# A change to a kernel

A Trainium2 kernel in raw Bass. Each change is traced through the code before it is run; then its result is given, and at the end why.

## The inputs

From the reference program:

~~~python
kernel_name = 'mk_gnn_resnorm_d2_gnn_r8_237d4e'
~~~

The reference program's inputs, by name, type and shape:

~~~text
x: float32 [6250, 128]
src: int32 [100000]
dst: int32 [100000]
edge_attr_3: float32 [100000, 3]
edge_weight: float32 [100000]
L0_gnn_W_lin: float32 [128, 128]
L0_gnn_Wf1: float32 [50, 128]
L0_gnn_bf1: float32 [128]
L0_gnn_Wf2: float32 [128, 128]
L0_gnn_bf2: float32 [128]
L0_gnn_Wm1: float32 [128, 128]
L0_gnn_bm1: float32 [128]
L0_gnn_Wm2: float32 [128, 128]
L0_gnn_bm2: float32 [128]
L1_gnn_W_up0: float32 [32, 32]
L1_gnn_W_up1: float32 [32, 32]
L1_gnn_mlp_w0: float32 [8, 64]
L1_gnn_mlp_b0: float32 [64]
L1_gnn_mlp_w1: float32 [64, 64]
L1_gnn_mlp_b1: float32 [64]
L1_gnn_mlp_w2: float32 [64, 128]
L1_gnn_mlp_b2: float32 [128]
L1_gnn_W_out0: float32 [64, 32]
L1_gnn_W_out1: float32 [64, 32]
~~~

## The kernel

This version passes the check below. Parts that the changes do not touch are left out, as marked.

~~~python
from contextlib import ExitStack
import math
import numpy as np
import concourse.bass as bass
from concourse import mybir
F32 = mybir.dt.float32
BF16 = mybir.dt.bfloat16
I32 = mybir.dt.int32
I16 = mybir.dt.int16
ALU = mybir.AluOpType
ACT = mybir.ActivationFunctionType
AXES = mybir.AxisListType
P = 128
HALF_CHUNKS = 4
HALF = HALF_CHUNKS * P
SLOTS = 4
PAIR = 2 * HALF
WINDOW = 128
UNIT_TILES = 4
WIDE = 4
FEATURE_LOADS = 4
LN_EPS = 1e-5
EXP_CAP = 40.0
RADIAL, CUTOFF = 50, 5.0
BESSEL = 8
MUL = 32
HIDDEN = 64
AVG_DEGREE = 16.0
SPREAD = 64
ROWS = RADIAL + BESSEL
FAR = 8.0
def padded_edges(edges):
    return -(-edges // (SLOTS * HALF)) * SLOTS * HALF
def pad_receiver(nodes):
    return -(-nodes // P) * P
class Counter:
    def __init__(self, eng=None, it=0):
        self.eng, self.it, self.known = eng, it, {}
    def value(self, scale, offset):
        if self.eng is None:
            return offset
        if (scale, offset) not in self.known:
            self.known[scale, offset] = self.eng.snap(self.it * scale + offset)
        return self.known[scale, offset]
class Half:
    def __init__(self, rel, count, counter=None):
        self.rel, self.count, self.counter = rel, count, counter or Counter()
        self.slot, self.pair_slot, self.parity = rel % SLOTS, rel // 2 % 2, rel % 2
    def real(self):
        return self.counter.eng is not None or 0 <= self.rel < self.count
    def before(self, k):
        return Half(self.rel - k, self.count, self.counter)
    def number(self, scale=1, plus=0):
        return self.counter.value(SLOTS * scale, self.rel * scale + plus)
    def upto(self, back=0):
        return self.counter.value(SLOTS, self.rel + 1 - back)
    def pair_upto(self, back=0):
        return self.counter.value(SLOTS // 2, self.rel // 2 + 1 - back)
    def pair(self):
        return self.counter.value(SLOTS // 2, self.rel // 2)
    def uses(self, scale, back=0):
        return self.counter.value(scale, (self.rel // SLOTS + 1 - back) * scale)
def wait(eng, sem, value):
    if not isinstance(value, int) or value > 0:
        eng.wait_ge(sem, value)
def all_halves(iterations, step, behind):
    count = iterations * SLOTS
    for n in range(count + behind):
        step(Half(n, count))
def for_halves(eng, iterations, step, behind):
    count = iterations * SLOTS
    peeled = min(2, iterations)
    for n in range(peeled * SLOTS):
        step(Half(n, count))
    if iterations > peeled:
        with eng.Fori(peeled, iterations) as it:
            counter = Counter(eng, it)
            for s in range(SLOTS):
                step(Half(s, count, counter))
    for n in range(count, count + behind):
        step(Half(n, count))
class Unit:
    def __init__(self, rel, tiles, rows, counter=None):
        self.rel, self.tiles, self.rows, self.counter = rel, tiles, rows, counter or Counter()
        self.slot, self.wide_slot = rel % 2, rel % WIDE
        self.cols = tiles * P if rows == P else rows
    def upto(self, back=0):
        return self.counter.value(WIDE, self.rel + 1 - back)
    def uses(self, scale):
        return self.counter.value(scale, (self.rel // WIDE + 1) * scale)
    def tile(self, scale=1, plus=0):
        return self.counter.value(WIDE * UNIT_TILES * scale, self.rel * UNIT_TILES * scale + plus)
def fixed_unit(number, nodes):
    if number < 0 or number * UNIT_TILES * P >= nodes:
        return None
    left = nodes - number * UNIT_TILES * P
    tiles = min(UNIT_TILES, -(-left // P))
    assert tiles == 1 or left >= tiles * P
    return Unit(number, tiles, min(P, left))
# ... lines 100 to 112 left out
def each_unit(eng, nodes, step):
    def own(back):
        if back(0) is not None:
            step(back(0))
    for_units(eng, nodes, own, 0)
def complete_after(edges, nodes, halves):
    whole = nodes // (UNIT_TILES * P)
    ends = [edges / HALF * math.sqrt((u + 1) * UNIT_TILES * P / nodes) for u in range(whole)]
    return [min(2 * math.ceil((e + 1.5) / 2), halves) for e in ends] + [halves]
def build(nc, x, src, dst, edge_attr, edge_weight, W_lin, Wf1, bf1, Wf2, bf2, Wm1, bm1, Wm2, bm2,
# ... lines 123 to 127 left out
    chunks = halves * HALF_CHUNKS
    pairs = halves // 2
    pair_chunks = PAIR // P
    tiles = -(-nodes // P)
# ... lines 132 to 138 left out
    all_windows = width // WINDOW
    assert chans == P and pairs <= P and all_windows % 2 == 0
    def sb(name, shape, dt=F32):
        return ctx.enter_context(nc.sbuf_tensor(name, shape, dt))
    def sem(name):
        return ctx.enter_context(nc.semaphore(name))
    def sems(name, n):
        return [sem(f"{name}{i}") for i in range(n)]
    h_dram = nc.dram_tensor("h_table", (nodes, P), F32).ap()
    v_dram = nc.dram_tensor("up_table", (nodes, P), F32).ap()
    near_dram = nc.dram_tensor("near_lengths", (halves, HALF), F32).ap()
    emb_dram = nc.dram_tensor("radial_embedding", (pairs, 2 * BESSEL, HALF), F32).ap()
# ... lines 151 to 177 left out
    neg_centers = sb("neg_centers", [P, 1])
    dst_f = sb("dst_f", [pairs, PAIR])
    fits_row = sb("fits_row", [pairs, 1])
    sorted_flag = sb("sorted_flag", [1, 1], I32)
    senders = sb("senders", [P, pairs, pair_chunks], I32)
    dstT = sb("dstT", [P, pairs, pair_chunks])
    relT = sb("relT", [P, pairs, pair_chunks])
    dirT = sb("dirT", [P, pairs, pair_chunks, 3])
    bases = sb("bases", [1, halves], I32)
    wt_space = sb("wt_space", [P, PAIR])
    wt_rows = wt_space[0:pairs, :]
    all_chunks = pairs * pair_chunks
    attr = scratch[0:pairs, 0:3 * PAIR]
    squares = scratch[:, 3 * PAIR:3 * PAIR + 3 * all_chunks]
    norm = wt_space[:, 0:all_chunks]
# ... lines 193 to 196 left out
    hid = sb("hid", [P, 2, HALF])
    src_i = sb("src_i", [pairs, PAIR], I32)
    dst_i = sb("dst_i", [pairs, PAIR], I32)
    msg = sb("msg", [P, 2, HALF_CHUNKS, 2 * P + MUL])
    dots = sb("dots", [P, 2, HALF_CHUNKS, 3, MUL])
# ... lines 202 to 206 left out
    msg_flat = msg[:, :, :, :].rearrange("p a b c -> p (a b c)")
    src_f, rel2 = msg_flat[0:pairs, 0:PAIR], msg_flat[0:pairs, PAIR:2 * PAIR]
    rel_f = rel2.rearrange("g (a b) -> g a b", b=HALF)
    def rows_of(like):
        return like[0:pairs, :, :].rearrange("p a b -> p (a b)")
    fits, beyond = rows_of(soft), rows_of(hid)
    unit_in = sb("unit_in", [P, WIDE, UNIT_TILES, P])
# ... lines 214 to 222 left out
    bank = [ctx.enter_context(nc.psum_tensor(f"bank{i}", [P, HALF], F32)) for i in range(8)]
# ... lines 224 to 249 left out
    def unit_sems(phase):
        by_dma = {k: sems(f"{phase}_{k}", WIDE) for k in ("loaded", "stored")}
        return by_dma | {k: sem(f"{phase}_{k}") for k in
                         ("normed", "turned", "copied", "product", "ready")}
    def dense_sems(phase):
        return {k: sem(f"{phase}_{k}") for k in
                ("first", "capped", "soft_e", "soft_l", "hidden", "second", "stats", "moments",
                 "log", "inverse", "saved", "normed", "turned", "copied", "product")}
    def norm_sems(phase):
        return {k: sem(f"{phase}_{k}") for k in
                ("second", "stats", "moments", "log", "inverse", "saved")}
# ... lines 261 to 264 left out
    def edge_sems(layer):
        by_dma = {"r_in": sems(f"L{layer}_r_in", 2), "landed": sems(f"L{layer}_landed", SLOTS)}
        own = (("squared", "basis", "capped", "exped", "logged", "soft"),
               ("act1", "filt2", "act2", "dots", "scaled", "dot", "ways"))[layer]
        return by_dma | {k: sem(f"L{layer}_{k}") for k in
                         ("filt1", "filt", "msg", "window", "added") + own}
    L0, L1 = edge_sems(0), edge_sems(1)
    every = [{k: sems(f"every{n}_{k}", 2) for k in ("onehot", "window", "added")} for n in range(2)]
    def stores_of(slot):
        return 16 * (1 + last_unit // WIDE + (slot <= last_unit % WIDE))
    def early_at(n):
        return next((u for u in early if complete[u.rel] == n), None)
    def row_tile(u, t):
        return x_sb[0:u.rows, u.rel * UNIT_TILES + t, :]
    def unit_cols(u):
        return slice(u.rel * UNIT_TILES * P, u.rel * UNIT_TILES * P + u.cols)
    def table_rows(u):
        first = u.rel * UNIT_TILES * P
        return sums[0:u.rows, 1, first:first + u.tiles * P].rearrange("p (t c) -> p t c", c=P)
    block = ctx.enter_context(nc.Block())
    def at(start, size):
        return slice(start, start + size) if isinstance(start, int) else bass.ds(start, size)
    def by_chunk(tile_T, h):
        columns = tile_T[:, :, :].rearrange("p a b -> p (a b)")
        return columns[:, at(h.number(HALF_CHUNKS), HALF_CHUNKS)]
# ... lines 290 to 297 left out
        def constant(ins):
            made[0] += 1
            ins.then_inc(s_const, 1)
            pool.wait_ge(s_const, made[0])
# ... lines 302 to 328 left out
        def table_stored(sm):
            for s in range(WIDE):
                pool.wait_ge(sm["stored"][s], stores_of(s))
        def gather(sm, table):
            for n in range(halves):
                if n >= SLOTS:
                    pool.wait_ge(sm["msg"], n - SLOTS + 1)
                for j in range(HALF_CHUNKS):
                    chunk = n * HALF_CHUNKS + j
                    pick = senders[:, chunk // pair_chunks,
                                   chunk % pair_chunks:chunk % pair_chunks + 1]
                    pool.indirect_dma_start(sent[:, n % SLOTS, j, :], None, table,
                                            bass.IndirectOffsetOnAxis(pick, 0))\
                        .then_inc(sm["landed"][n % SLOTS], 16)
# ... lines 343 to 348 left out
    def _(sp):
        sp.dma_start(src_i[:], src.rearrange("(g e) -> g e", e=PAIR)).then_inc(d_rows[0], 16)
        sp.dma_start(W_lin_sb[:], W_lin).then_inc(d_wlin, 16)
        def store_table(sm, table, u):
            wait(sp, sm["ready"], u.upto())
            rows = table[at(u.tile(P), u.cols), :]
            sp.dma_start(rows.rearrange("(t p) c -> p t c", p=u.rows),
                         rows_out[u.wide_slot][0:u.rows, 0:u.tiles, :])\
                .then_inc(sm["stored"][u.wide_slot], 16)
        def load_and_store(back):
            u, b = back(0), back(4)
            if u is not None:
                wait(sp, table0["turned"], u.upto(WIDE))
                rows = x[at(u.tile(P), u.cols), :]
                sp.dma_start(unit_in[0:u.rows, u.wide_slot, 0:u.tiles, :],
                             rows.rearrange("(t p) c -> p t c", p=u.rows))\
                    .then_inc(table0["loaded"][u.wide_slot], 16)
            if b is not None:
                store_table(table0, h_dram, b)
# ... lines 368 to 379 left out
        def load_features(piece):
            n = whole // FEATURE_LOADS
            some = slice(piece * n, (piece + 1) * n)
            rows = x[some.start * P:some.stop * P, :].rearrange("(t p) c -> p t c", p=P)
            sp.dma_start(x_sb[:, some, :], rows).then_inc(d_x, 16)
            if piece == 0 and nodes % P:
                sp.dma_start(x_sb[0:nodes % P, whole, :], x[whole * P:nodes, :]).then_inc(d_x, 16)
# ... lines 387 to 434 left out
        def load_embedding(h):
            if h.parity:
                return
            g = h.pair_slot
            wait(sp, L1["filt1"], h.pair_upto(2))
            sp.dma_start(emb_in[:, g, :],
                         emb_dram[at(h.pair(), 1), :, :].rearrange("a k e -> (a k) e"))\
                .then_inc(L1["r_in"][g], 16)
        def store_units(some, ready, table, rows_of_unit, sem):
            for u in some:
                sp.wait_ge(ready, u.rel + 1)
                rows = table[unit_cols(u), :]
                sp.dma_start(rows.rearrange("(t p) c -> p t c", p=u.rows), rows_of_unit(u))\
                    .then_inc(sem, 16)
        def out_rows(u):
            return x_sb[0:u.rows, u.rel * UNIT_TILES:u.rel * UNIT_TILES + u.tiles, :]
# ... lines 451 to 486 left out
        def number_windows():
            for q in range(2):
                a.activation(numbers[q], iota[:, :], ACT.Copy).then_inc(s_numbers, 1)
        act.wait_ge(s_const, 9)
        number_windows()
        def unit_soft_log(sm, u):
            wait(act, sm["capped"], u.upto())
            tile_ = unit_soft[u.slot][:, 0:u.cols]
            a.activation(tile_, tile_, ACT.Exp).then_inc(sm["soft_e"], 1)
            wait(act, sm["soft_e"], u.upto())
            a.activation(tile_, tile_, ACT.Ln, scale=0.5, bias=half_const[:, :])\
                .then_inc(sm["soft_l"], 1)
        def root(sm, u):
            rows, q = slice(0, u.rows), slice(0, u.tiles)
            wait(act, sm["moments"], u.upto())
            a.activation(inverse[rows, u.rel, q], mean_var[rows, u.rel, q, 1], ACT.Ln,
                         bias=eps[rows, :]).then_inc(sm["log"], 1)
            wait(act, sm["log"], u.upto())
            a.activation(inverse[rows, u.rel, q], inverse[rows, u.rel, q], ACT.Exp, scale=-0.5)\
                .then_inc(sm["inverse"], 1)
        def all_roots(sm):
            act.wait_ge(sm["moments"], len(units))
            a.activation(inverse_all[:, :, :], mean_var[:, :, :, 1], ACT.Ln, bias=eps[:, :])\
                .then_inc(sm["log"], 1)
            act.wait_ge(sm["log"], 1)
            a.activation(inverse_all[:, :, :], inverse_all[:, :, :], ACT.Exp, scale=-0.5)\
                .then_inc(sm["inverse"], 1)
        def make_basis(h):
            g = h.pair_slot
            used = slice(0, SPREAD + ROWS)
            rows = basis[used, g, :]
            wait(act, L0["r_in"][g], h.uses(64))
            a.activation(rows, rows, ACT.Square, bias=neg_centers[used, :])\
                .then_inc(L0["squared"], 1)
            wait(act, L0["squared"], h.pair_upto())
            a.activation(rows, rows, ACT.Exp, scale=exp_scale[used, :], bias=exp_bias[used, :])\
                .then_inc(L0["basis"], 1)
        def soft_log(sm, parity, n, cols_n, use):
            wait(act, sm["capped"], use)
            tile_ = soft[:, parity, 0:cols_n]
            a.activation(tile_, tile_, ACT.Exp).then_inc(sm[n[0]], 1)
            wait(act, sm[n[0]], use)
            a.activation(tile_, tile_, ACT.Ln, scale=0.5, bias=half_const[:, :])\
                .then_inc(sm[n[1]], 1)
# ... lines 531 to 582 left out
    def _(pe):
# ... lines 584 to 588 left out
        def turn_rows(rows):
            if turns[0] >= 2:
                pe.wait_ge(s_turned, turns[0] - 1)
            for j, r in enumerate(rows):
                last = t_.transpose(quads[6 + turns[0] % 2][:, j, 0:pairs], r,
                                    ident[0:pairs, 0:pairs])
            last.then_inc(s_turn, 1)
            turns[0] += 1
        def turn_all(tile_rows):
            for j in range(0, pair_chunks, 4):
                turn_rows([tile_rows[:, (j + i) * P:(j + i + 1) * P] for i in range(4)])
# ... lines 600 to 602 left out
        def turn_unit(sm, u):
            if sm is table0:
                wait(pe, sm["loaded"][u.wide_slot], u.uses(16))
            else:
                wait(pe, sm["normed"], u.upto())
            wait(pe, sm["copied"], u.upto(2))
            for t in range(u.tiles):
                last = t_.transpose(bank[u.slot][:, t * P:t * P + u.rows],
                                    unit_in[0:u.rows, u.wide_slot, t, :], ident[0:u.rows, 0:u.rows])
            last.then_inc(sm["turned"], 1)
        def product_unit(sm, u, weight):
            wait(pe, sm["copied"], u.upto())
            wait(pe, sm["ready"], u.upto(2))
            for t in range(u.tiles):
                last = t_.matmul(quads[2 + u.slot][0:u.rows, t, :],
                                 unit_T[:, u.slot, t * P:t * P + u.rows], weight[:],
                                 start=True, stop=True)
            last.then_inc(sm["product"], 1)
        def tables(sm, weight):
            def step(back):
                if back(0) is not None:
                    turn_unit(sm, back(0))
                if back(1) is not None:
                    product_unit(sm, back(1), weight)
            for_units(pe, nodes, step, 1)
# ... lines 628 to 638 left out
        pe.wait_ge(s_turned, 12)
        t_.matmul(bank[6][0:1, 0:1], fits_row[:], ones[0:pairs, :], start=True, stop=True)\
            .then_inc(s_flag, 1)
        def products(out_bank, n_tiles, rows, lhs, weight, which):
            for j in range(n_tiles):
                t_.matmul(out_bank[0:rows, j, :], lhs(j), weight, start=(j == 0), stop=False,
                          skip_group_check=True)
            return t_.matmul(out_bank[0:rows, 0:n_tiles, :], ones_bf[:, 0:rows],
                             bias3[:, which:which + 1, :].broadcast_to([3, n_tiles, P]),
                             start=False, stop=True, skip_group_check=True)
        def window_sums(sm, h, outputs):
            p = h.parity
            wait(pe, sm["msg"], h.upto())
            b = h.before(2)
            wait(pe, sm["added"], b.upto())
            ps = winps[p][:, :].rearrange("p (k n) -> p k n", n=WINDOW)
            for k in range(outputs):
                for j in range(HALF_CHUNKS):
                    last = t_.matmul(ps[:, k, :], msg[:, p, j, k * P:(k + 1) * P],
                                     onehot[:, p, j, :], start=(j == 0),
                                     stop=(j == HALF_CHUNKS - 1))
            last.then_inc(sm["window"], 1)
# ... lines 661 to 676 left out
        def after(h, k):
            return Half(h.rel + k, h.count, h.counter)
# ... lines 679 to 692 left out
        def filter0(h):
            p = h.parity
            b = h.before(1)
            wait(pe, L0["msg"], b.upto())
            wait(pe, L0["soft"], h.upto())
            products(filtB[0], HALF_CHUNKS, P, lambda j: hid[:, p, j * P:(j + 1) * P],
                     Wf2_sb[:], 0).then_inc(L0["filt"], 1)
        def hidden1(h):
            g = h.pair_slot
            wait(pe, L1["r_in"][g], h.uses(16))
            b = h.before(2)
            wait(pe, L1["act1"], b.pair_upto())
            t_.matmul(bank[0][:, :], w0_sb[:], emb_in[:, g, :], start=True, stop=True)\
                .then_inc(L1["filt1"], 1)
        def second1(h):
            g = h.pair_slot
            wait(pe, L1["act1"], h.pair_upto())
            b = h.before(2)
            wait(pe, L1["act2"], b.pair_upto())
            t_.matmul(bank[1][:, :], w1_sb[:], h1[:, g, :], start=True, stop=True)\
                .then_inc(L1["filt2"], 1)
        def filter1(h):
            p, g = h.parity, h.pair_slot
            b = h.before(2)
            wait(pe, L1["msg"], b.upto())
            wait(pe, L1["act2"], h.pair_upto())
            rows = slice(p * HIDDEN, (p + 1) * HIDDEN)
            products(filtB[p], HALF_CHUNKS, P, lambda j: h2[rows, g, j * P:(j + 1) * P],
                     w2_sb[rows, :], 2).then_inc(L1["filt"], 1)
        def first_unit(sm, u, out_bank):
            wait(pe, L0["added"], complete[u.rel] if sm is dense0 else halves)
            t_.matmul(out_bank[:, 0:u.cols], Wm1_sb[:], sums[:, 0, unit_cols(u)],
                      start=True, stop=True).then_inc(sm["first"], 1)
        def add_features(out_quads, u):
            return t_.matmul(out_quads[0:u.rows, 0:u.tiles, :], ident[0:u.rows, 0:u.rows],
                             x_sb[0:u.rows, u.rel * UNIT_TILES:u.rel * UNIT_TILES + u.tiles, :],
                             start=False, stop=True, skip_group_check=True)
        def second_unit(sm, u, out_quads):
            wait(pe, sm["hidden"], u.upto())
            pe.wait_ge(d_x, 16 * (FEATURE_LOADS + bool(nodes % P)))
            products(out_quads, u.tiles, u.rows,
                     lambda t: unit_hid[u.slot][:, t * P:t * P + u.rows], Wm2_sb[:], 1)
            add_features(out_quads, u).then_inc(sm["second"], 1)
        def turn_new(sm, u, out_bank):
            wait(pe, sm["normed"], u.upto())
            for t in range(u.tiles):
                last = t_.transpose(out_bank[:, t * P:t * P + u.rows], row_tile(u, t),
                                    ident[0:u.rows, 0:u.rows])
            last.then_inc(sm["turned"], 1)
        def up_unit(sm, u, out_quads):
            wait(pe, sm["copied"], u.upto())
            pe.wait_ge(d_up, 16 * 18)
            for t in range(u.tiles):
                last = t_.matmul(out_quads[0:u.rows, t, :],
                                 unit_T[:, u.slot, t * P:t * P + u.rows], W_up_sb[:],
                                 start=True, stop=True)
            last.then_inc(sm["product"], 1)
        def layer0(h):
            if h.parity == 0 and h.real():
                hidden0(h)
            b = h.before(5)
            if b.real():
                window_sums(L0, b, 1)
            b = h.before(3)
            if b.real():
                filter0(b)
            u = early_at(h.rel - 7)
            if u is not None:
                wait(pe, s_rows, u.upto(1))
                first_unit(dense0, u, bank[3])
            u = early_at(h.rel - 9)
            if u is not None:
                second_unit(dense0, u, quads[3])
            u = early_at(h.rel - 11)
            if u is not None and u is not early[-1]:
                turn_new(dense0, u, bank[3])
            u = early_at(h.rel - 12)
            if u is not None and u is not early[-1]:
                up_unit(dense0, u, quads[3])
        def finish0():
            a, b, c = early[-1], late[0], late[1]
            first_unit(dense0, b, bank[0])
            first_unit(dense0, c, bank[1])
            turn_new(dense0, a, bank[3])
            second_unit(dense0, b, quads[6])
            second_unit(dense0, c, quads[7])
            up_unit(dense0, a, quads[3])
            turn_new(dense0, b, bank[0])
            turn_new(dense0, c, bank[1])
            up_unit(dense0, b, quads[6])
            up_unit(dense0, c, quads[7])
        def units_any():
            for u in units:
                first_unit(dense0_any, u, bank[0])
                second_unit(dense0_any, u, quads[6])
                wait(pe, dense0_any["saved"], u.upto())
            for u in units:
                turn_new(dense0_any, u, bank[0])
                up_unit(dense0_any, u, quads[6])
                wait(pe, s_rows, u.upto())
        def output_unit(sm, u, out_quads):
            wait(pe, L1["added"], complete[u.rel] if sm is dense1 else halves)
            pe.wait_ge(s_weights, 2)
            for t in range(u.tiles):
                first = (u.rel * UNIT_TILES + t) * P
                for k, w in enumerate((W_outA, W_outB)):
                    t_.matmul(out_quads[0:u.rows, t, :], sums[:, k, first:first + u.rows], w[:],
                              start=(t == k == 0), stop=False, skip_group_check=True)
            add_features(out_quads, u).then_inc(sm["second"], 1)
        def outputs_any():
            for u in units:
                output_unit(dense1_any, u, quads[6])
                wait(pe, dense1_any["saved"], u.upto())
        def layer1(h):
            if h.parity == 0 and h.real():
                hidden1(h)
            b = h.before(1)
            if h.parity == 1 and b.real():
                second1(b)
            b = h.before(3)
            if b.real():
                filter1(b)
            b = h.before(5)
            if b.real():
                window_sums(L1, b, 2)
            u = early_at(h.rel - 6)
            if u is not None:
                wait(pe, s_done, u.upto(2))
                output_unit(dense1, u, quads[6 + u.slot])
        def layer0_any(h):
            if h.parity == 0:
                hidden0(h)
            filter0(h)
            every_window(L0, every[0], h, 1)
        def layer1_any(h):
            if h.parity == 0:
                hidden1(h)
                second1(h)
            filter1(h)
            every_window(L1, every[1], h, 2)
        def tables_read(sm):
            pe.wait_ge(sm["ready"], last_unit + 1)
        tables_read(table0)
        pe.wait_ge(d_weights, 16 * 5)
        pe.wait_ge(d_bparts, 48)
        pe.wait_ge(s_flag, 2)
        flag = pe.value_load(sorted_flag[0:1, 0:1], min_val=0, max_val=1)
        with pe.If(flag):
            all_halves(iterations, layer0, 6)
            finish0()
        with pe.Else():
            for_halves(pe, iterations, layer0_any, 0)
            units_any()
        flag = pe.value_load(sorted_flag[0:1, 0:1], min_val=0, max_val=1)
        with pe.If(flag):
            all_halves(iterations, layer1, 5)
            wait(pe, s_done, len(early))
            for u in late:
                output_unit(dense1, u, quads[6 + u.slot])
        with pe.Else():
            for_halves(pe, iterations, layer1_any, 0)
            outputs_any()
    @block.vector
    def _(dve):
        v = nc.vector
        steps = [0]
        def then(ins):
            steps[0] += 1
            ins.then_inc(s_own, 1)
            dve.wait_ge(s_own, steps[0])
        turned = [0]
        def copy_turn(tile_T):
            for j in (0, 4):
                turned[0] += 1
                dve.wait_ge(s_turn, turned[0])
                v.tensor_copy(tile_T[:, :, j:j + 4].rearrange("p g j -> p j g"),
                              quads[6 + (turned[0] - 1) % 2][:, :, 0:pairs]).then_inc(s_turned, 1)
        for w_sb in (w0_sb, w1_sb, W_up_sb, W_outA, W_outB):
            last = v.memset(w_sb[:], 0.0)
        last.then_inc(s_blocks, 1)
        dve.wait_ge(d_rows[0], 16)
        v.tensor_copy(src_f, src_i[:]).then_inc(s_dve, 1)
        dve.wait_ge(d_rows[1], 16)
        v.tensor_copy(dst_f[:], dst_i[:]).then_inc(s_dve, 1)
        copy_turn(senders)
        dve.wait_ge(s_dve, 2)
        d3 = dst_f[:, :].rearrange("g (a b) -> g a b", b=HALF)
        v.tensor_tensor(rel_f, d3, d3[:, :, 0:1].broadcast_to([pairs, 2, HALF]),
                        ALU.subtract).then_inc(s_dve, 1)
        dve.wait_ge(d_rows[2], 16)
        then(v.tensor_scalar(beyond, wt_rows, 1.0, FAR, ALU.is_gt, ALU.mult))
        v.scalar_tensor_tensor(out=wt_rows, in0=wt_rows, scalar=0.0, in1=beyond, op0=ALU.max,
                               op1=ALU.add).then_inc(s_near, 1)
        then(v.tensor_scalar(fits, rel2, 0.0, None, ALU.is_ge))
        then(v.scalar_tensor_tensor(out=fits, in0=rel2, scalar=float(WINDOW), in1=fits,
                                    op0=ALU.is_lt, op1=ALU.mult))
        then(v.scalar_tensor_tensor(out=fits, in0=dst_f[:], scalar=float(nodes), in1=fits,
                                    op0=ALU.is_ge, op1=ALU.max))
        then(v.memset(sums[:, 0, :], 0.0))
        then(v.memset(mean_var[:, :, :, :], 1.0))
        dve.wait_ge(s_const, 9)
        delta = np.float32(CUTOFF) / np.float32(RADIAL - 1)
        number = neg_centers
        pair_no = is_radial
        then(v.tensor_scalar(pair_no[:], number[:], 0.0, None, ALU.add))
        then(v.tensor_scalar(pair_no[SPREAD:P, :], number[SPREAD:P, :], float(SPREAD), None,
                             ALU.add))
        then(v.tensor_scalar(lowest[:], pair_no[:], float(complete[0] // 2),
                             float(UNIT_TILES * P), ALU.is_ge, ALU.mult))
        for u in early[1:]:
            then(v.tensor_scalar(is_bessel[:], pair_no[:], float(complete[u.rel] // 2),
                                 float(UNIT_TILES * P), ALU.is_ge, ALU.mult))
            then(v.tensor_tensor(lowest[:], lowest[:], is_bessel[:], ALU.add))
        then(v.scalar_tensor_tensor(out=fits, in0=dst_f[:], scalar=lowest[0:pairs, :], in1=fits,
                                    op0=ALU.is_ge, op1=ALU.mult))
        v.tensor_reduce(fits_row[:], fits, AXES.X, ALU.min).then_inc(s_fits, 1)
        then(v.tensor_scalar(is_radial[:], number[:], float(RADIAL), None, ALU.is_lt))
        then(v.tensor_scalar(is_bessel[:], number[:], float(RADIAL), None, ALU.is_ge))
        then(v.tensor_scalar(exp_bias[:], number[:], -float(RADIAL), -1.0 / (BESSEL - 1), ALU.add,
                             ALU.mult))
        then(v.tensor_tensor(exp_bias[:], exp_bias[:], is_bessel[:], ALU.mult))
        then(v.scalar_tensor_tensor(out=number[:], in0=number[:], scalar=-float(delta),
                                    in1=is_radial[:], op0=ALU.mult, op1=ALU.mult))
        then(v.tensor_tensor(neg_centers[:], number[:], exp_bias[:], ALU.add))
        then(v.tensor_scalar(exp_bias[:], is_bessel[:], 0.5 * math.log(BESSEL), None, ALU.mult))
        then(v.tensor_scalar(exp_scale[:], is_radial[:], -float(1.0 / (2.0 * delta * delta)), None,
                             ALU.mult))
        then(v.scalar_tensor_tensor(out=exp_scale[:], in0=is_bessel[:],
                                    scalar=-0.5 * (BESSEL - 1) ** 2, in1=exp_scale[:],
                                    op0=ALU.mult, op1=ALU.add))
        dve.wait_ge(d_bias, 16 * 9)
        then(v.tensor_scalar(bf1_s, bf1_c, -math.log(2.0), None, ALU.add))
        then(v.tensor_scalar(bm1_s, bm1_c, -math.log(2.0), None, ALU.add))
        b_all = brow[:, :, :].rearrange("a b c -> a (b c)")
        r_all = brest[:, :, :].rearrange("a b c -> a (b c)")
        then(v.tensor_copy(bparts[:, 0, :], b_all))
        then(v.tensor_tensor(r_all, b_all, bparts[:, 0, :], ALU.subtract))
        then(v.tensor_copy(bparts[:, 1, :], r_all))
        then(v.tensor_tensor(r_all, r_all, bparts[:, 1, :], ALU.subtract))
        v.tensor_copy(bparts[:, 2, :], r_all).then_inc(s_weights, 1)
        copy_turn(dstT)
        for c in range(3):
            copy_turn(dirT[:, :, :, c])
        copy_turn(relT)
        dve.wait_ge(s_flag, 1)
        v.tensor_scalar(sorted_flag[:], bank[6][0:1, 0:1], pairs - 0.5, None, ALU.is_ge)\
            .then_inc(s_flag, 1)
        def one_hots(h, sm):
            p = h.parity
            b = h.before(2)
            wait(dve, sm["window"], b.upto())
            v.tensor_tensor(onehot[:, p],
                            by_chunk(relT, h).rearrange("p (j a) -> p j a", a=1)
                            .broadcast_to([P, HALF_CHUNKS, WINDOW]),
                            numbers[p].rearrange("p (a n) -> p a n", a=1)
                            .broadcast_to([P, HALF_CHUNKS, WINDOW]), ALU.is_equal)
        def add_window(sm, h, outputs, base):
            ps = winps[h.parity][:, :].rearrange("p (k n) -> p k n", n=WINDOW)
            wait(dve, sm["window"], h.upto())
            b = h.before(1)
            wait(dve, sm["added"], b.upto())
            here = sums[:, 0:outputs, at(base, WINDOW)]
            v.tensor_tensor(here, here, ps[:, 0:outputs, :], ALU.add).then_inc(sm["added"], 1)
        def cap0(h):
            p = h.parity
            b = h.before(2)
            wait(dve, L0["soft"], b.upto())
            wait(dve, L0["filt1"], h.upto())
            v.tensor_scalar(soft[:, p, :], filtA[h.slot][:, :], bf1_c, EXP_CAP, ALU.add, ALU.min)\
                .then_inc(L0["capped"], 1)
        def soft0(h):
            p = h.parity
            b = h.before(2)
            wait(dve, L0["filt"], b.upto())
            wait(dve, L0["logged"], h.upto())
            v.scalar_tensor_tensor(out=hid[:, p, :], in0=filtA[h.slot][:, :], scalar=bf1_s,
                                   in1=soft[:, p, :], op0=ALU.add, op1=ALU.max)\
                .then_inc(L0["soft"], 1)
        def msg0(h):
            p = h.parity
            wait(dve, L0["filt"], h.upto())
            wait(dve, L0["landed"][h.slot], h.uses(64))
            b = h.before(2)
            wait(dve, L0["window"], b.upto())
            v.tensor_tensor(msg[:, p, :, 0:P], filtB[0], sent[:, h.slot], ALU.mult)\
                .then_inc(L0["msg"], 1)
        def msg1(h):
            p = h.parity
            filt = filtB[p].rearrange("p j (i m) -> p j i m", m=MUL)
            rows = sent[:, h.slot]
            vec = rows[:, :, MUL:].rearrange("p j (c m) -> p j c m", m=MUL)
            cube = [P, HALF_CHUNKS, 3, MUL]
            dirs = ways[p].rearrange("p j (c m) -> p j c m", m=1).broadcast_to(cube)
            v.tensor_copy(ways[p], dirT[:, :, :, :].rearrange("p a b c -> p (a b) c")
                          [:, at(h.number(HALF_CHUNKS), HALF_CHUNKS), :])\
                .then_inc(L1["ways"], 1)
            wait(dve, L1["ways"], h.upto())
            wait(dve, L1["landed"][h.slot], h.uses(64))
            v.tensor_tensor(dots[:, p], vec, dirs, ALU.mult).then_inc(L1["dots"], 1)
            wait(dve, L1["filt"], h.upto())
            b = h.before(2)
            wait(dve, L1["window"], b.upto())
            scaled = msg[:, p, :, :].rearrange("p j (q m) -> p j q m", m=MUL)[:, :, 0:9:8, :]
            v.tensor_tensor(scaled, filt[:, :, 0:2, :],
                            rows[:, :, 0:MUL].rearrange("p j (a m) -> p j a m", a=1)
                            .broadcast_to([P, HALF_CHUNKS, 2, MUL]), ALU.mult)\
                .then_inc(L1["scaled"], 1)
            wait(dve, L1["dots"], h.upto())
            v.tensor_reduce(dot[:, p], dots[:, p].rearrange("p j c m -> p j m c"), AXES.X, ALU.add)\
                .then_inc(L1["dot"], 1)
            v.tensor_tensor(msg[:, p, :, MUL:P].rearrange("p j (c m) -> p j c m", m=MUL), vec,
                            filt[:, :, 2:3, :].broadcast_to(cube), ALU.mult)
            wait(dve, L1["scaled"], h.upto())
            v.tensor_tensor(msg[:, p, :, P + MUL:2 * P].rearrange("p j (c m) -> p j c m", m=MUL),
                            msg[:, p, :, 2 * P:].rearrange("p j (a m) -> p j a m", a=1)
                            .broadcast_to(cube), dirs, ALU.mult)
            wait(dve, L1["dot"], h.upto())
            v.tensor_tensor(msg[:, p, :, P:P + MUL], filt[:, :, 3, :], dot[:, p], ALU.mult)\
                .then_inc(L1["msg"], 1)
        def loop_layer(step, lag):
            def load_bases(first, n):
                if n <= 0:
                    return []
                _, values = nc.values_load_multi_w_load_instructions(
                    bases[0:1, at(first, n)], engines=[mybir.EngineType.DVE], min_val=0,
                    max_val=width - WINDOW, skip_runtime_bounds_check_because="receivers are nodes")
                return values
            count = iterations * SLOTS
            for first in range(-lag, count, SLOTS):
                values = load_bases(max(first, 0), min(first + SLOTS, count) - max(first, 0))
                for i in range(first, min(first + SLOTS, count)):
                    step(Half(i + lag, count), values[i - max(first, 0)] if i >= 0 else None)
        raw = dirT[:, :, :, :].rearrange("p g j c -> p (g j c)")
        def squared_lengths(part):
            if part == 0:
                dve.wait_ge(s_turned, 12)
                v.tensor_tensor(squares, raw, raw, ALU.mult).then_inc(s_norm, 1)
            else:
                dve.wait_ge(d_near, 16)
                dve.wait_ge(s_norm, 1)
                v.tensor_reduce(norm, squares.rearrange("p (e c) -> p e c", c=3), AXES.X, ALU.add)\
                    .then_inc(s_norm, 1)
        def unit_directions(part):
            if part == 0:
                dve.wait_ge(s_norm, 3)
                then(v.tensor_scalar(norm, norm, 1e-12, None, ALU.add))
                then(v.reciprocal(norm, norm))
            else:
                then(v.tensor_tensor(raw.rearrange("p (e c) -> p e c", c=3),
                                     raw.rearrange("p (e c) -> p e c", c=3),
                                     norm.rearrange("p (e a) -> p e a", a=1)
                                     .broadcast_to([P, all_chunks, 3]), ALU.mult))
        def output_weights():
            dve.wait_ge(d_up, 16 * 18)
            out_scale = 1.0 / (math.sqrt(2 * MUL) * AVG_DEGREE)
            root3 = math.sqrt(3.0)
            for k, w_sb in enumerate((W_outA, W_outB)):
                v.tensor_scalar(w_sb[0:MUL, 0:MUL], W_out_in[0:MUL, k, :], out_scale, None,
                                ALU.mult)
                for c in range(3):
                    cs = slice(MUL * (c + 1), MUL * (c + 2))
                    last = v.tensor_scalar(w_sb[cs, MUL + c:P:3], W_out_in[cs, k, :],
                                           out_scale * (root3 if k else 1.0), None, ALU.mult)
            last.then_inc(s_weights, 1)
        def cap_unit(sm, u, source):
            wait(dve, sm["first"], u.upto())
            v.tensor_scalar(unit_soft[u.slot][:, 0:u.cols], source[:, 0:u.cols], bm1_c, EXP_CAP,
                            ALU.add, ALU.min).then_inc(sm["capped"], 1)
        def max_unit(sm, u, source):
            wait(dve, sm["soft_l"], u.upto())
            wait(dve, sm["second"], u.upto(2))
            v.scalar_tensor_tensor(out=unit_hid[u.slot][:, 0:u.cols], in0=source[:, 0:u.cols],
                                   scalar=bm1_s, in1=unit_soft[u.slot][:, 0:u.cols], op0=ALU.add,
                                   op1=ALU.max).then_inc(sm["hidden"], 1)
        def statistics(sm, u, source):
            rows = slice(0, u.rows)
            wait(dve, sm["second"], u.upto())
            for t in range(u.tiles):
                last = v.bn_stats(stats[rows, u.slot, t, :], source[rows, t, :])
            last.then_inc(sm["stats"], 1)
            wait(dve, sm["stats"], u.upto())
            for t in range(u.tiles):
                last = v.bn_aggr(mean_var[rows, u.rel, t, :], stats[rows, u.slot, t, :])
            last.then_inc(sm["moments"], 1)
        def normalise(u, source, scales, signal):
            rows = slice(0, u.rows)
            for t in range(u.tiles):
                last = v.tensor_scalar(row_tile(u, t), source(t), mean_var[rows, u.rel, t, 0:1],
                                       scales[rows, u.rel, t:t + 1], ALU.subtract, ALU.mult)
            last.then_inc(signal, 1)
        def normed_unit(u, source):
            wait(dve, dense0["inverse"], u.upto())
            normalise(u, lambda t: source[0:u.rows, t, :], inverse, dense0["normed"])
        def copy_turned(sm, u, source):
            wait(dve, sm["turned"], u.upto())
            wait(dve, sm["product"], u.upto(2))
            v.tensor_copy(unit_T[:, u.slot, 0:u.cols], source[:, 0:u.cols]).then_inc(sm["copied"], 1)
        def copy_rows(sm, u, source):
            wait(dve, sm["product"], u.upto())
            v.tensor_scalar(table_rows(u), source[0:u.rows, 0:u.tiles, :], 1.0 / math.sqrt(MUL),
                            None, ALU.mult).then_inc(s_rows, 1)
        def clear_sums(u):
            end = width if u is units[-1] else u.rel * UNIT_TILES * P + u.cols
            v.memset(sums[:, 0, u.rel * UNIT_TILES * P:end], 0.0)
        def save_unit(sm, u, source):
            v.tensor_copy(x_sb[0:u.rows, u.rel * UNIT_TILES:u.rel * UNIT_TILES + u.tiles, :],
                          source[0:u.rows, 0:u.tiles, :]).then_inc(sm["saved"], 1)
        def finish0():
            a, b, c = early[-1], late[0], late[1]
            cap_unit(dense0, b, bank[0])
            cap_unit(dense0, c, bank[1])
            normed_unit(a, quads[3])
            max_unit(dense0, b, bank[0])
            max_unit(dense0, c, bank[1])
            for u in units:
                dve.sem_inc(dense0_any["capped"], 1)
            copy_turned(dense0, a, bank[3])
            statistics(dense0, b, quads[6])
            statistics(dense0, c, quads[7])
            copy_rows(dense0, a, quads[3])
            normed_unit(b, quads[6])
            normed_unit(c, quads[7])
            copy_turned(dense0, b, bank[0])
            copy_turned(dense0, c, bank[1])
            copy_rows(dense0, b, quads[6])
            copy_rows(dense0, c, quads[7])
            for u in units:
                dve.sem_inc(dense0_any["moments"], 1)
            for u in late:
                clear_sums(u)
        def units_any():
            for part in range(2):
                unit_directions(part)
            output_weights()
            dve.wait_ge(dense0["soft_l"], len(units))
            dve.wait_ge(dense0["inverse"], len(units))
            for u in units:
                cap_unit(dense0_any, u, bank[0])
                max_unit(dense0_any, u, bank[0])
                statistics(dense0_any, u, quads[6])
                save_unit(dense0_any, u, quads[6])
            dve.wait_ge(dense0_any["inverse"], 1)
            for u in units:
                dve.wait_ge(dense0_any["saved"], len(units))
                normalise(u, lambda t: row_tile(u, t), inverse_all, dense0_any["normed"])
                copy_turned(dense0_any, u, bank[0])
                copy_rows(dense0_any, u, quads[6])
                clear_sums(u)
        def done_unit(u, source):
            wait(dve, dense1["inverse"], u.upto())
            normalise(u, lambda t: source[0:u.rows, t, :], inverse, s_done)
        def outputs_any():
            dve.wait_ge(dense1["inverse"], len(units))
            for u in units:
                statistics(dense1_any, u, quads[6])
                save_unit(dense1_any, u, quads[6])
            dve.wait_ge(dense1_any["inverse"], 1)
            dve.wait_ge(dense1_any["saved"], len(units))
            for u in units:
                normalise(u, lambda t: row_tile(u, t), inverse_all, s_done)
        def layer0(h, base):
            if h.counter.eng is None and h.rel in (5, 6):
                squared_lengths(h.rel - 5)
            if h.rel in (12, 14):
                unit_directions(h.rel // 2 - 6)
            if h.rel == 24:
                output_weights()
            b1, b2, b4, b6 = (h.before(i) for i in (1, 2, 4, 6))
            if b1.real():
                cap0(b1)
            if b4.real():
                one_hots(b4, L0)
                msg0(b4)
            if b6.real():
                add_window(L0, b6, 1, base)
            if b2.real():
                soft0(b2)
            u = early_at(h.rel - 8)
            if u is not None:
                cap_unit(dense0, u, bank[3])
            u = early_at(h.rel - 9)
            if u is not None:
                max_unit(dense0, u, bank[3])
                clear_sums(u)
            u = early_at(h.rel - 10)
            if u is not None:
                statistics(dense0, u, quads[3])
            u = early_at(h.rel - 11)
            if u is not None and u is not early[-1]:
                normed_unit(u, quads[3])
            u = early_at(h.rel - 12)
            if u is not None and u is not early[-1]:
                copy_turned(dense0, u, bank[3])
            u = early_at(h.rel - 13)
            if u is not None and u is not early[-1]:
                copy_rows(dense0, u, quads[3])
        def layer1(h, base):
            b4, b6 = h.before(4), h.before(6)
            if b6.real():
                add_window(L1, b6, 2, base)
            if b4.real():
                one_hots(b4, L1)
                msg1(b4)
            u = early_at(h.rel - 7)
            if u is not None:
                statistics(dense1, u, quads[6 + u.slot])
            u = early_at(h.rel - 9)
            if u is not None:
                done_unit(u, quads[6 + u.slot])
        def finish1():
            for u in late:
                statistics(dense1, u, quads[6 + u.slot])
            for u in late:
                done_unit(u, quads[6 + u.slot])
            for u in units:
                dve.sem_inc(dense1_any["moments"], 1)
        def every_window(sm, ev, h, outputs):
            first = h.number(all_windows // 2)
            targets = by_chunk(dstT, h)
            def hots(i, q):
                lo = i * (2 * WINDOW) + (q - 2) * WINDOW
                v.tensor_tensor(onehot[:, q],
                                targets.rearrange("p (j a) -> p j a", a=1)
                                .broadcast_to([P, HALF_CHUNKS, WINDOW]),
                                windows_iota[:, bass.ds(lo, WINDOW)]
                                .rearrange("p (a n) -> p a n", a=1)
                                .broadcast_to([P, HALF_CHUNKS, WINDOW]), ALU.is_equal)\
                    .then_inc(ev["onehot"][q], 1)
            with dve.Fori(1, all_windows // 2 + 1) as i:
                use = dve.snap(i + first)
                more = dve.snap(use + 1)
                for q in range(2):
                    dve.wait_ge(ev["window"][q], use)
                    hots(i, q)
                for q in range(2):
                    ps = winps[q][:, :].rearrange("p (k n) -> p k n", n=WINDOW)
                    here = sums[:, 0:outputs, bass.ds(i * (2 * WINDOW) + (q - 2) * WINDOW, WINDOW)]
                    dve.wait_ge(ev["window"][q], more)
                    v.tensor_tensor(here, here, ps[:, 0:outputs, :], ALU.add)\
                        .then_inc(ev["added"][q], 1)
            dve.sem_inc(sm["window"], 1)
            dve.wait_ge(ev["added"][1], h.number(all_windows // 2, all_windows // 2 + 1))
            dve.sem_inc(sm["added"], 1)
        def layer0_any(h):
            if h.counter.eng is None and h.rel == 0:
                for part in range(2):
                    squared_lengths(part)
            cap0(h)
            soft0(h)
            msg0(h)
            every_window(L0, every[0], h, 1)
        def layer1_any(h):
            msg1(h)
            every_window(L1, every[1], h, 2)
        dve.wait_ge(d_bases, 16)
        dve.wait_ge(s_flag, 2)
        flag = dve.value_load(sorted_flag[0:1, 0:1], min_val=0, max_val=1)
        dve.wait_ge(s_numbers, 2)
        with dve.If(flag):
            loop_layer(layer0, 6)
            finish0()
        with dve.Else():
            for u in units:
                dve.sem_inc(dense0["capped"], 1)
                dve.sem_inc(dense0["moments"], 1)
            for q in range(2):
                dve.sem_inc(every[0]["window"][q], 1)
                dve.sem_inc(every[0]["added"][q], 1)
            for_halves(dve, iterations, layer0_any, 0)
            units_any()
        dve.wait_ge(s_table, 16 * len(units))
        v.memset(sums[:, 1, :], 0.0)
        dve.wait_ge(dense0_any["inverse"], 1)
        flag = dve.value_load(sorted_flag[0:1, 0:1], min_val=0, max_val=1)
        with dve.If(flag):
            loop_layer(layer1, 6)
            finish1()
        with dve.Else():
            for u in units:
                dve.sem_inc(dense1["moments"], 1)
            for q in range(2):
                dve.sem_inc(every[1]["window"][q], 1)
                dve.sem_inc(every[1]["added"][q], 1)
            for_halves(dve, iterations, layer1_any, 0)
            outputs_any()
def kernel(**inputs):
    import concourse.bacc as bacc
    from concourse.bass_utils import run_bass_kernel_spmd
    x = np.ascontiguousarray(inputs["x"])
    nodes = x.shape[0]
    edges = inputs["src"].shape[0]
    more = padded_edges(edges) - edges
    arrays = {"x": x}
    for name, fill in (("src", 0), ("dst", pad_receiver(nodes)), ("edge_attr_3", 0),
                       ("edge_weight", 0)):
        a = np.asarray(inputs[name])
        tail = np.full((more,) + a.shape[1:], fill, a.dtype)
        arrays[name] = np.ascontiguousarray(np.concatenate([a, tail]))
    for name in ("L0_gnn_W_lin", "L0_gnn_Wf1", "L0_gnn_bf1", "L0_gnn_Wf2", "L0_gnn_bf2",
                 "L0_gnn_Wm1", "L0_gnn_bm1", "L0_gnn_Wm2", "L0_gnn_bm2", "L1_gnn_W_up0",
                 "L1_gnn_W_up1", "L1_gnn_mlp_w0", "L1_gnn_mlp_b0", "L1_gnn_mlp_w1",
                 "L1_gnn_mlp_b1", "L1_gnn_mlp_w2", "L1_gnn_mlp_b2", "L1_gnn_W_out0",
                 "L1_gnn_W_out1"):
        arrays[name] = np.ascontiguousarray(inputs[name])
    nc = bacc.Bacc("TRN2", target_bir_lowering=False, num_devices=1)
    args = [nc.dram_tensor(f"in_{k}", a.shape, mybir.dt.from_np(a.dtype), kind="ExternalInput").ap()
            for k, a in arrays.items()]
    args.append(nc.dram_tensor("out", x.shape, F32, kind="ExternalOutput").ap())
    with ExitStack() as ctx:
        build(nc, *args, ctx)
    r = run_bass_kernel_spmd(nc, [{f"in_{k}": a for k, a in arrays.items()}], core_ids=[0])
    return r.results[0]["out"]
~~~

## The check

Each version is built for the chip and then run in the instruction-level simulator with its race detector on. The run must end, and the outputs must be finite and agree with the reference within bounds. A version can fail by a data race, a semaphore race, a deadlock, NaN or inf, wrong values, a read of memory that it has not written, or a refusal by the build. The simulator fills memory that was never written with NaN and refuses most reads of bytes that still belong to an earlier tile.

## Change 1, to the kernel above

~~~diff
--- before.py
+++ after.py
@@ -935,7 +935,7 @@
             copy_turn(dirT[:, :, :, c])
         copy_turn(relT)
         dve.wait_ge(s_flag, 1)
-        v.tensor_scalar(sorted_flag[:], bank[6][0:1, 0:1], pairs - 0.5, None, ALU.is_ge)\
+        v.tensor_scalar(sorted_flag[:], bank[6][0:1, 0:1], pairs + 0.5, None, ALU.is_ge)\
             .then_inc(s_flag, 1)
         def one_hots(h, sm):
             p = h.parity
~~~

### Trace

1. The single hunk is in the vector block. The threshold in `v.tensor_scalar(sorted_flag[:], bank[6][0:1, 0:1], pairs - 0.5, None, ALU.is_ge)` becomes `pairs + 0.5`. It touches the [1,1] int32 `sorted_flag` and a read of bank 6. The semaphore `s_flag`, shapes and operand kinds stay the same.

2. What can bank 6 hold? `fits` starts as `is_ge` (0 or 1). It is then combined by `is_lt`/`mult`, `is_ge`/`max` and `is_ge`/`mult`, so each entry is 0 or 1. `fits_row` is its minimum along X. PE forms `t_.matmul(bank[6][0:1, 0:1], fits_row[:], ones[0:pairs, :], ...)`, a sum over `pairs` partitions. The maximum is exactly `pairs`, because small integers are exact in fp32. `pairs >= pairs + 0.5` is 0 for every input, whereas before it was 1 for input whose `fits_row` entries are all 1. The immediate is legal, and the write still increments `s_flag` to 2 before any `value_load`.

3. Consequence: every `If(flag)` takes `Else`. PE, DVE and any other reader load the same word, so the shown engines agree. If the drawn receivers already failed the test, nothing changes. Otherwise the general path has to stand by itself.

4. Is the general path right in value? `every_window` compares `by_chunk(dstT, h)` with `windows_iota` at `lo = i*256 + (q-2)*128`. For i=1 lo is 0 and 128; for the last i, `all_windows // 2`, q=1 ends at `width`. Each half is compared with every window, so no order among receivers is needed. It adds into `sums`, cleared earlier by `then(v.memset(sums[:, 0, :], 0.0))`.

5. Semaphores of the first trips: `Else` gives `every[0]` window and added 1 each. For h=0, i=1, use=1: the window wait passes, `hots` signals onehot, and DVE then waits for window 2, which needs PE. PE's `every_window` is left out, so its side cannot be checked. For h=1, i=1, use is `all_windows//2 + 1`, reached after the previous half's last product. The closing wait on added[1] at `all_windows//2 + 1` for h=0 counts the seed plus all trips. A loop half uses `number`, which adds `it*SLOTS*scale`, so middle and last trips continue the count.

6. Does the edge pipeline close up? `layer0_any` on DVE runs `cap0`, `soft0`, `msg0`, then windows. PE runs `hidden0` per pair (partly left out), then `filter0`, which needs msg of h-1 and soft of h. For h=0 the first is skipped by `wait`. `msg0` for h=2 needs `L0["window"]` at 1, supplied by `dve.sem_inc(sm["window"], 1)`. Gather for n=4 needs msg 1. No cycle shows. ACT's order in both layers is left out.

7. Do the shared dense steps on ACT hang? DVE seeds `dense0["capped"]` and `dense0["moments"]` for every unit and later waits `soft_l` and `inverse` at `len(units)`. What do those ACT steps read? `mean_var` has `then(v.memset(mean_var[:, :, :, :], 1.0))`, so `root` sees written bytes. `unit_soft` would be read by Exp before any `cap_unit`, if ACT runs that step unconditionally. Its declaration is left out, so this question stays open.

8. `units_any`: for u=0 PE writes bank 0 after `L0["added"]` reaches `halves`. DVE caps, ACT takes the log, DVE makes `unit_hid`, PE fills quads 6, DVE takes moments and saves. PE waits `saved` at 1 before u=1 reuses either bank. The second sweep orders turn, copy, product and `copy_rows`, with PE waiting `s_rows`. The last unit does the same. All `saved` are awaited before `normalise` works in place, and `clear_sums` follows every first product. The PSUM page's warning about two engines in one bank and quadrant is met by these waits.

9. Layer 1: `s_table` is awaited before `v.memset(sums[:, 1, :], 0.0)`, so the stored rows are no longer being read. `Else` seeds `dense1["moments"]` and `every[1]`. `hidden1(h)` and `second1(h)` run in one trip; `second1` needs act1 of that pair. `msg1` for h=2 waits on window 1, given by the DVE increment. `outputs_any` waits `dense1["inverse"]` before overwriting `mean_var`, then saves and normalises in place with `inverse_all`, and signals `s_done`.

10. Weighing: the constant makes the fast path unreachable, and the other path computes the same result for any receiver order. No printed line fails. The riskiest new access is ACT's early read of `unit_soft`, which no printed line closes; the nearest counterpart, `mean_var`, is closed by its memset to 1.0. The forecast is that the version passes, only slower, with some doubt from the unprinted lines.

Verdict before the run: it passes the check (chance of passing: 79 in 100).

### Result

The version deadlocked.

~~~text
DeadlockException: Deadlock detected!
simulate(): machine quiescent with 19 timeline(s) still parked — deadlock:
  core 0 I-12583: parked on SemWait { wait: SyncWait { sync_type: semaphore, id: 164, ant_name: Some("any0_hidden"), wait_mode: sem_ge_imm, wait_value: Some(1), wait_reg: None }, receive_overhead_ns: 12 }
  core 0 I-23044: parked on SemWait { wait: SyncWait { sync_type: semaphore, id: 118, ant_name: Some("s_own"), wait_mode: sem_ge_imm, wait_value: Some(49), wait_reg: None }, receive_overhead_ns: 7 }
  core 0 I-2642: parked on SemWait { wait: SyncWait { sync_type: semaphore, id: 130, ant_name: Some("s_table"), wait_mode: sem_ge_imm, wait_value: Some(208), wait_reg: None }, receive_overhead_ns: 8 }
  core 0 I-6203: parked on SemWait { wait: SyncWait { sync_type: semaphore, id: 187, ant_name: Some("s_rows"), wait_mode: sem_ge_imm, wait_value: Some(1), wait_reg: None }, receive_overhead_ns: 0 }
  core 0 I-7818: parked on SemWait { wait: SyncWait { sync_type: semaphore, id: 161, ant_name: Some("any0_capped"), wait_mode: sem_ge_imm, wait_value: Some(1), wait_reg: None }, receive_overhead_ns: 8 }
[cut]
~~~

## Trying a fix

The vector engine waits for `s_own` at 49. `then` takes that number from `steps[0]`, a Python count that advances while code is emitted, taken branch or not. Before the branch it makes 25 + 2*(early units - 1) steps. The `s_table` target 208 = 16*13 gives 13 units, likely 11 early and two late, so 45. The `If` body emits `unit_directions` at `h.rel` 12 and 14: 46 to 48. In `Else`, `units_any` emits it again, with 49 first, but only 46 increments have run. `any0_capped`, `any0_hidden`, `s_rows` and `s_table` wait behind it; the list is cut. The threshold `pairs + 0.5` sends execution there. `Else` must start from the count before `If`. Both bodies add three, so restoring it mends every target. The turn counters advance outside branches.

~~~diff
--- before.py
+++ after.py
@@ -1249,8 +1249,10 @@
         flag = dve.value_load(sorted_flag[0:1, 0:1], min_val=0, max_val=1)
         dve.wait_ge(s_numbers, 2)
+        steps_before = steps[0]
         with dve.If(flag):
             loop_layer(layer0, 6)
             finish0()
         with dve.Else():
+            steps[0] = steps_before
             for u in units:
                 dve.sem_inc(dense0["capped"], 1)
~~~

The three waits in `Else` become 46, 47 and 48, each matching the increment just issued, so `units_any` can go on to `output_weights` and `cap_unit`. The fast branch keeps its numbers, and both branches end at 48. No instruction, semaphore or memory is added. The risk is a second fault in code that the stall kept from running: the rest of the dense sweep and the whole general layer 1, whose PE window loop and ACT order are unprinted. The printed counts there agree. Chance of passing: 86 in 100.

The patched version passed the check.

The run confirms that restoring the count lets the general path finish within the bounds; the patched version was not run on a chip. The patch cures the fault: it changes only the three wait targets in `Else`, adds no order and gives up neither an overlap nor any part of the change. It leaves the `If` branch's targets as they were, and this run does not take that branch. The code shows no other printed place to mend.

## Why change 1 failed

The rule comes from the code: Python traces both branches, and only one runs, so a wait value counted while tracing must match the increments that run on the path taken. Each branch can start from the count that held before the first, or the second branch can first issue the increments that it lacks. What protected these lines before the change was the flag: the check's inputs evidently kept the `If`, which is traced first and so had correct targets. A chip taking the `Else` without the repair would hang too: nothing else printed increments `s_own` (not run).

The trace in hindsight. Step 8 went wrong. It began `units_any` at the loop over units and skipped the lines before it: `for part in range(2): unit_directions(part)`. Step 4 quotes a line that calls `then`, and so does step 7, but no step looked into `then` or its counter. The trace followed the runtime semaphores of the `Else` and never asked what tracing the untaken `If` leaves behind. The printed `steps = [0]` and the callers of `unit_directions` under each branch show this without any count of units.

Step 10's "No printed line fails" does not hold. Steps 2 and 3 hold: the flag is always 0. The doubt in step 7 about `unit_soft` was not the failure: the patched version takes the same path, with only the `s_own` targets changed, and passes the simulator, which settles nothing about a chip.

To carry over. When a change makes the other branch of a runtime `If`/`Else` run, check every Python counter that supplies wait values and is advanced while either branch is traced. The second branch can start from the count that held before the first, or issue the missing increments itself. If the counter is used after the branches, both must also leave the semaphore at that count.
